# Set-up phase rescheduled: split key-weight load, image-key product through the state layout, later value turn and weight loads

A Trainium2 kernel in raw Bass, reviewed for correctness before it was run.

## The reference

~~~python
import numpy as np
import jax
import jax.numpy as jnp
def _softmax(x, axis=-1):
    return jax.nn.softmax(x, axis=axis)
def _gelu(x):
    return jax.nn.gelu(x, approximate=True)
def _silu(x):
    return jax.nn.silu(x)
def _sigmoid(x):
    return jax.nn.sigmoid(x)
def _layernorm(x, axis=-1, eps=1e-05):
    m = jnp.mean(x, axis=axis, keepdims=True)
    v = jnp.var(x, axis=axis, keepdims=True)
    return (x - m) / jnp.sqrt(v + eps)
def _scatter_add(tgt, idx, src, axis=0):
    return tgt.at[idx].add(src)
def _segment_sum(src, seg, n):
    return jax.ops.segment_sum(src, seg, n)
kernel_name = 'mk_cond_resid_d2_seqx_r2_710a6b'
def setup_inputs(seed: int=0):
    np.random.seed(seed)
    _w = jnp.asarray
    def _rec_inputs():
        import jax
        import jax.numpy as jnp
        _rk = jax.random.key(seed)
        x = -0.0002919 + 1 * jax.random.normal(jax.random.fold_in(_rk, 1), (8, 512, 512), jnp.float32)
        _lenS = 512 - jax.random.randint(jax.random.fold_in(_rk, 7), (8,), 0, max(1, 512 // 4) + 1, jnp.int32)
        _lenS2 = 512 - jax.random.randint(jax.random.fold_in(_rk, 8), (8,), 0, max(1, 512 // 4) + 1, jnp.int32)
        cond_1024 = 0.0061147 + 1.02565 * jax.random.normal(jax.random.fold_in(_rk, 11), (8, 512), jnp.float32)
        _validS = jnp.arange(512)[None, :] < _lenS[:, None]
        _validS2 = jnp.arange(512)[None, :] < _lenS2[:, None]
        _causal = jnp.tril(jnp.ones((512, 512), dtype=bool))
        mask_Bx1x1xS_ff0 = jnp.where(jnp.ones((8, 1, 1, 512), dtype=bool), 0.0, -1000000000.0).astype(jnp.float32)
        return (x, cond_1024, mask_Bx1x1xS_ff0)
    x, cond_1024, mask_Bx1x1xS_ff0 = _rec_inputs()
    def _L0_cond_setup():
        import jax, jax.numpy as jnp
        import numpy as np
        EMBED = 512
        HEADS = 16
        HDIM = EMBED // HEADS
        MASK_OUT = -10000.0
        def _split_heads(t):
            B, T, _ = t.shape
            return t.reshape(B, T, HEADS, HDIM).transpose(0, 2, 1, 3)
        key = jax.random.key(seed)
        ks = jax.random.split(key, 12)
        B, S = (4, 1023)
        scale = 0.02
        return {'word_hidden_states': jax.random.normal(ks[0], (B, S, EMBED), jnp.float32), 'image_hidden_states': jax.random.normal(ks[1], (B, EMBED), jnp.float32), 'attention_mask': jnp.zeros((B, 1, 1, S), jnp.float32), 'c_attn_w': jax.random.normal(ks[2], (EMBED, 3 * EMBED), jnp.float32) * scale, 'c_attn_b': jnp.zeros((3 * EMBED,), jnp.float32), 'c_proj_w': jax.random.normal(ks[3], (EMBED, EMBED), jnp.float32) * scale, 'c_proj_b': jnp.zeros((EMBED,), jnp.float32), 'uk_w': jax.random.normal(ks[4], (EMBED, EMBED), jnp.float32) * scale, 'uk_b': jnp.zeros((EMBED,), jnp.float32), 'uv_w': jax.random.normal(ks[5], (EMBED, EMBED), jnp.float32) * scale, 'uv_b': jnp.zeros((EMBED,), jnp.float32)}
    _L0_cond_all = _L0_cond_setup()
    _L0_cond_in = {k: v for k, v in _L0_cond_all.items() if k in ('c_attn_w', 'c_attn_b', 'c_proj_w', 'c_proj_b', 'uk_w', 'uk_b', 'uv_w', 'uv_b')}
    del _L0_cond_all
    def _L1_cond_setup():
        import jax, jax.numpy as jnp
        import numpy as np
        N, T, D, H = (64, 256, 512, 512)
        key = jax.random.key(seed)
        k1, k2, k3, k4 = jax.random.split(key, 4)
        x = jax.random.normal(k1, (N, T, D), dtype=jnp.float32)
        h0 = jax.random.normal(k2, (N, H), dtype=jnp.float32)
        Wx = jax.random.normal(k3, (D, H), dtype=jnp.float32) / np.sqrt(D)
        Wh = jax.random.normal(k4, (H, H), dtype=jnp.float32) / np.sqrt(H)
        b = jnp.zeros((H,), dtype=jnp.float32)
        return {'x': x, 'h0': h0, 'Wx': Wx, 'Wh': Wh, 'b': b}
    _L1_cond_all = _L1_cond_setup()
    _L1_cond_in = {k: v for k, v in _L1_cond_all.items() if k in ('Wx', 'Wh', 'b')}
    del _L1_cond_all
    return {'x': x, 'cond_1024': cond_1024, 'mask_Bx1x1xS_ff0': mask_Bx1x1xS_ff0, 'L0_cond_c_attn_w': _L0_cond_in['c_attn_w'], 'L0_cond_c_attn_b': _L0_cond_in['c_attn_b'], 'L0_cond_c_proj_w': _L0_cond_in['c_proj_w'], 'L0_cond_c_proj_b': _L0_cond_in['c_proj_b'], 'L0_cond_uk_w': _L0_cond_in['uk_w'], 'L0_cond_uk_b': _L0_cond_in['uk_b'], 'L0_cond_uv_w': _L0_cond_in['uv_w'], 'L0_cond_uv_b': _L0_cond_in['uv_b'], 'L1_cond_Wx': _L1_cond_in['Wx'], 'L1_cond_Wh': _L1_cond_in['Wh'], 'L1_cond_b': _L1_cond_in['b']}
def reference(x, cond_1024, mask_Bx1x1xS_ff0, L0_cond_c_attn_w, L0_cond_c_attn_b, L0_cond_c_proj_w, L0_cond_c_proj_b, L0_cond_uk_w, L0_cond_uk_b, L0_cond_uv_w, L0_cond_uv_b, L1_cond_Wx, L1_cond_Wh, L1_cond_b):
    import jax
    import jax.numpy as jnp
    def _L0_cond_ref(word_hidden_states, image_hidden_states, attention_mask, c_attn_w, c_attn_b, c_proj_w, c_proj_b, uk_w, uk_b, uv_w, uv_b):
        import jax, jax.numpy as jnp
        import numpy as np
        EMBED = 512
        HEADS = 16
        HDIM = EMBED // HEADS
        MASK_OUT = -10000.0
        def _split_heads(t):
            B, T, _ = t.shape
            return t.reshape(B, T, HEADS, HDIM).transpose(0, 2, 1, 3)
        B, S, _ = word_hidden_states.shape
        qkv = word_hidden_states @ c_attn_w + c_attn_b
        q_word, k_word, v_word = jnp.split(qkv, 3, axis=-1)
        img = image_hidden_states[:, None, :]
        k_img = img @ uk_w.T + uk_b
        v_img = img @ uv_w.T + uv_b
        k = jnp.concatenate([k_img, k_word], axis=1)
        v = jnp.concatenate([v_img, v_word], axis=1)
        q = _split_heads(q_word)
        k = _split_heads(k)
        v = _split_heads(v)
        scores = jnp.einsum('bhqd,bhkd->bhqk', q, k) / jnp.sqrt(jnp.float32(HDIM))
        qi = jnp.arange(S)[:, None]
        kj = jnp.arange(S + 1)[None, :]
        causal = kj <= qi + 1
        scores = jnp.where(causal[None, None], scores, jnp.float32(MASK_OUT))
        zero_col = jnp.zeros(attention_mask.shape[:-1] + (1,), attention_mask.dtype)
        mask = jnp.concatenate([zero_col, attention_mask], axis=-1)
        scores = scores + mask
        attn = jax.nn.softmax(scores, axis=-1)
        out = jnp.einsum('bhqk,bhkd->bhqd', attn, v)
        out = out.transpose(0, 2, 1, 3).reshape(B, S, EMBED)
        out = out @ c_proj_w + c_proj_b
        return out
    def _L1_cond_ref(x, h0, Wx, Wh, b):
        import jax, jax.numpy as jnp
        import numpy as np
        N, T, D, H = (64, 256, 512, 512)
        xw = jnp.einsum('ntd,dh->nth', x, Wx) + b
        def step(prev_h, xw_t):
            next_h = jnp.tanh(prev_h @ Wh + xw_t)
            return (next_h, next_h)
        _, hs = jax.lax.scan(step, h0, jnp.swapaxes(xw, 0, 1))
        return jnp.swapaxes(hs, 0, 1)
    x = x + _L0_cond_ref(x, cond_1024, mask_Bx1x1xS_ff0, L0_cond_c_attn_w, L0_cond_c_attn_b, L0_cond_c_proj_w, L0_cond_c_proj_b, L0_cond_uk_w, L0_cond_uk_b, L0_cond_uv_w, L0_cond_uv_b)
    x = x + _L1_cond_ref(x, cond_1024, L1_cond_Wx, L1_cond_Wh, L1_cond_b)
    return x
_drawn_inputs = setup_inputs
def setup_inputs(seed=0):
    import zlib
    import numpy as np
    out = dict(_drawn_inputs(seed))
    spreads = {'L0_cond_c_attn_b': (0.0, 0.1),
     'L0_cond_c_proj_b': (0.0, 0.1),
     'L0_cond_uk_b': (0.0, 2.0),
     'L0_cond_uv_b': (0.0, 0.8),
     'L1_cond_b': (0.0, 0.1)}
    factors = {'L0_cond_uk_w': 8.0, 'L0_cond_uv_w': 7.353}
    for name, (base, spread) in spreads.items():
        noise = np.random.default_rng([zlib.crc32(name.encode()), seed]).standard_normal(out[name].shape)
        drawn = base * np.exp(spread * noise) if base else spread * noise
        out[name] = jnp.asarray(drawn.astype(out[name].dtype))
    for name, factor in factors.items():
        out[name] = (out[name] * factor).astype(out[name].dtype)
    return out
~~~

## The kernel before

This version passed the check below.

Parts that the change does not touch are left out, as marked.

~~~python
from contextlib import ExitStack
import concourse.bass as bass
from concourse import mybir
P = 128
Q = 32
B = 8
S = 512
D = 512
H = 16
DH = D // H
C = D // P
HC = H // C
BLOCKS = S // P
PAIRS = B // 2
W = P // 2
PARTS = S // W
QUADS = 2
PAIRED = 2
TRIPS = PARTS * QUADS
UNITS = 2 * H
HEADS = TRIPS * UNITS
GROUPS = HEADS // HC
STEPS = W // QUADS
HALF = STEPS // 2
OUTS = S // HALF
SCALE = DH ** -0.5
ROOT = DH ** 0.5
BANK = 512
GROUP = 4
FIRST = S - W
PROBS = 5
TURNED = 6
ROOM = 2 * 2 * S
LOADS = 5
SPLIT_AT = (11, 11, 11, 11, 11, 11, 11, 11)
CHUNK_AT = (13, 13, 13, 13, 13, 13, 13, 13)
VTILES = 2
XTILES = 3
PACE = 0.7
TURN_LAG = 4
PV_LAG = 10
F32 = mybir.dt.float32
F32R = mybir.dt.float32r
ALU = mybir.AluOpType
ACT = mybir.ActivationFunctionType
AX = mybir.AxisListType
WEIGHT_LOADS = 16 * 2
SETUP_LOADS = 16 * 9
SPLITS = (0, 2, 4, 6, 1, 3, 5, 7)
LAGS = {
    "DVE": {"xsplit": 0.7, "k": 0.2, "v": 0.2, "imgscore": 0.2, "softmax": 0.2, "turn": 0.2, "imgprob": 0.0,
            "total": 0.5, "norm": 0.2, "attnlow": 0.9, "proj": 0.2, "step": 0.1, "hist": 0.8,
            "vimg": 0.2, "wproj": 0.8},
    "ACT": {"xsplit": 0.0, "q": 0.2, "softmax": 0.8, "turn": 0.2, "imgprob": 0.2, "imgturn": 0.2,
            "rowturn": 0.2, "norm": 0.6, "step": 0.5, "out": 0.2, "wproj": 0.0},
    "POOL": {"mskload": 0.9, "mskscale": 1.0, "vstore": 1.0, "out": 1.0, "k": 0.7, "vimg": 1.6},
    "SP": {"xload": 0.8, "vimgload": 0.9, "k": 0.7, "kqload": 0.8, "vload": 0.5},
}
DENSE_KINDS = ("vfirst", "q", "k", "v", "imgscore", "imgturn", "rowturn", "proj", "out")
def block_of(g):
    return g // QUADS
def keys(g):
    return W * (block_of(g) + 1)
def tiles_of(g):
    return -(-keys(g) // P)
def tile_places():
    places, at = [], 0
    for group in range(GROUPS):
        size = 2 * keys(group // 8)
        if at + size > ROOM:
            at = 0
        over = [m + 1 for m, (_, begin, width) in enumerate(places) if at < begin + width and begin < at + size]
        places.append((max(over + [group - LOADS + 1, 0]), at, size))
        at += size
    return places
PLACES = tile_places()
# ... lines 77 to 83 left out
V_LOADS = v_loads()
def main_order():
    out, seen, loads = [], set(), [("kqload", group, 0, 0.0) for group in range(GROUPS) if not PLACES[group][0]]
    loads += [("vload", group, 0, 0.0) for group in range(VTILES)]
    def emit(events):
        for event in events:
            out.append(event)
            seen.add(event[:3])
            for load in list(loads):
                trip, k = divmod(load[1], 8)
                if (("k", trip, k % C) if load[0] == "kqload" else ("vstore", trip, k // C)) in seen:
                    out.append(load)
                    loads.remove(load)
    def chunk(g, c):
        return [("q", g, c, 1.5), ("k", g, c, 1.5), ("imgscore", g, c, 0.5)]
    def values(g, e):
        return [("vfirst", g, e, 1.45), ("v", g, e, 1.45), ("vstore", g, e, 0.0)]
    def begin(g):
        return [("xsplit", g, k, 0.0) for k in range(2)]
    def finish(g):
        return ([("proj", g, c, 1.5) for c in range(C)] + [("xload", g + XTILES, 0, 0.0)] * (g + XTILES < TRIPS)
                + [("finished", g, 0, 0.0)])
    emit([("mskload", 0, 0, 0.0), ("mskload", 0, 1, 0.0), ("mskscale", 0, 0, 0.0), ("mskscale", 0, 1, 0.0)]
         + chunk(0, 0) + [("vimg", 0, 0, 3.7)] + chunk(0, 1) + chunk(0, 2) + [("xload", 1, 0, 0.0), ("xload", 2, 0, 0.0)])
    side, until = [], 0
    for u in range(HEADS + 2 * H):
        g, h = divmod(u, UNITS)
        block, h2 = divmod(u, H)
        if h == 0 and g < TRIPS:
            side, until = (chunk(g, 3) + values(g, 0) if g == 0 else []) + values(g, 1), 9 if g else 5
        if g == 0 and h in (5, 6, 7, 8):
            emit([("wproj", 0, h - 5, 0.0)])
        if u == 9:
            emit([("vimgload", 0, 0, 0.0)])
        if h == 10 and 0 < g <= TRIPS:
            side, until = finish(g - 1), 12
        if g + 1 < TRIPS and h == SPLIT_AT[block_of(g)]:
            emit(begin(g + 1))
        if g + 1 < TRIPS and h == CHUNK_AT[block_of(g)]:
            side += chunk(g + 1, 0) + chunk(g + 1, 1) + chunk(g + 1, 2) + values(g + 1, 0) + chunk(g + 1, 3)
            until = UNITS - 1
        if h2 == 8 and 0 < block <= 2 * TRIPS:
            emit([("norm", block - 1, 0, 0.9)])
            if block < 2 * TRIPS:
                emit([("vimgload", block // 2, block % 2, 0.0)])
        if h2 == 9 and 0 < block <= 2 * TRIPS:
            emit([("attnlow", block - 1, 0, 0.0)])
            if block + 1 < 2 * TRIPS:
                emit([("mskscale", (block + 1) // 2, (block + 1) % 2, 0.0)])
        if u >= PV_LAG and (u - PV_LAG) % HC == 0 and u - PV_LAG < HEADS:
            v = (u - PV_LAG) // HC
            if v + VTILES < GROUPS:
                loads.append(("vload", v + VTILES, 0, 0.0))
            emit([("pv", v, 0, 0.1 + 0.213 * keys(v // 8) / P)])
        if TURN_LAG <= u < HEADS + TURN_LAG:
            v = u - TURN_LAG
            emit([("turn", v, 0, 0.05 + 0.11 * tiles_of(v // UNITS))])
        if u < HEADS:
            if u % HC == 0:
                emit([("score", v, 0, 0.06 + 0.06 * keys(g) / P) for v in range(u, u + HC)])
            emit([("softmax", v, 0, 0.0) for v in ((u,), (u, u + 1), (u + 1,), ())[u % HC]])
            if u % HC == HC - 1:
                loads += [("kqload", group, 0, 0.0) for group in range(GROUPS) if PLACES[group][0] == u // HC + 1]
            if h2 == 15 and block + 2 < 2 * TRIPS:
                emit([("mskload", (block + 2) // 2, block % 2, 0.0)])
# ... lines 149 to 159 left out
def order():
# ... lines 161 to 177 left out
    def put(kind, g, i, w):
# ... lines 179 to 181 left out
        for name, lags in LAGS.items():
            if kind == "k" and name == ("POOL" if g == 0 else "SP"):
                continue
            if kind in lags or (name, kind, g) == ("ACT", "xsteps", 0):
                plan[name].append((clock + lags.get(kind, 0.0), kind, g, i))
    def step(t):
        if t % GROUP == 0 and t < FIRST:
            put("xsteps", t // GROUP, 0, 0.9)
# ... lines 190 to 207 left out
def attention_recurrence(nc, x, cond, mask, w_qkv, b_qk, b_v, w_proj, b_proj, uk_w, uk_b, uv_w, uv_b,
                         w_x, w_h, b_h, ident_in, causal_in, headmask_in, out):
    ORDER = order()
# ... lines 211 to 228 left out
    with ExitStack() as ctx:
        def sb(name, shape, dt=F32):
            return ctx.enter_context(nc.sbuf_tensor(name, shape, dt))
        def sem(name):
            return ctx.enter_context(nc.semaphore(name))
# ... lines 234 to 277 left out
        dense = [ctx.enter_context(nc.psum_tensor(f"dense{i}", [P, BANK], F32)) for i in range(2)]
        scores = [ctx.enter_context(nc.psum_tensor(f"scores{i}", [P, BANK], F32)) for i in range(HC)]
        pv = ctx.enter_context(nc.psum_tensor("pv", [P, BANK], F32))
        rec = ctx.enter_context(nc.psum_tensor("rec", [P, BANK], F32))
# ... lines 282 to 299 left out
        raw_qkv[1::2] = [probs[:].rearrange("p a n -> p (a n)")[:, 0:W2],
                         probs[:].rearrange("p a n -> p (a n)")[:, W2:2 * W2],
                         x1T[:].rearrange("p f t -> p (f t)")[:, 0:W2], vbuf[:, C * D:C * D + W2]]
        raw_proj = [x1_flat[:, D * (C + c):D * (C + c) + D] for c in range(C)]
        imgTx = rbc.rearrange("p f (b h) -> p f b h", b=B)
        pre_all = pre[:].rearrange("p f q -> p (f q)")
        diagonal = states[:, 1:1 + GROUP * (P + 1)].rearrange("p (s n) -> p s n", s=GROUP)[:, :, 0:P].rearrange(
            "p s (f b z) -> p f b s z", f=C, b=B)[:, :, :, :, 0]
        k_dram = nc.dram_tensor("k_dram", [B, C, P, S], F32, kind="Internal").ap()
        v_dram = nc.dram_tensor("v_dram", [B, S, D], F32, kind="Internal").ap()
        vimg_dram = nc.dram_tensor("vimg_dram", [B, H, D], F32, kind="Internal").ap()
        weights_loaded = sem("weights_loaded")
        qkv_loaded = [sem(f"qkv_loaded{i}") for i in range(2 * C)]
        proj_loaded = sem("proj_loaded")
        key_loaded = sem("key_loaded")
        value_loaded = sem("value_loaded")
        values_copied = sem("values_copied")
        high_ready = sem("high_ready")
        low_ready = sem("low_ready")
        setup_loaded = sem("setup_loaded")
        setup_turned = sem("setup_turned")
        setup_copied = sem("setup_copied")
        setup_product = sem("setup_product")
        zeroed = sem("zeroed")
        image_ready = sem("image_ready")
        kimg_ready = sem("kimg_ready")
        x_loaded = [[sem(f"x_loaded{i}_{k}") for k in range(2)] for i in range(XTILES)]
        msk_loaded = [sem(f"msk_loaded{e}") for e in range(2)]
        vimg_loaded = sem("vimg_loaded")
        vimg_stored = sem("vimg_stored")
        mask_scaled = sem("mask_scaled")
        mask_ready = sem("mask_ready")
        k_stored = [sem(f"k_stored{i}") for i in range(C)]
        k_stored_first = [sem(f"k_stored_first{i}") for i in range(C)]
        tile_loaded = [sem(f"tile_loaded{i}") for i in range(LOADS)]
        v_stored = [sem(f"v_stored{e}") for e in range(2)]
        v_loaded = [sem(f"v_loaded{i}") for i in range(VTILES)]
        dense_ready = sem("dense_ready")
# ... lines 338 to 383 left out
        def rec_bank(k):
            return scores[0] if k >= FIRST // GROUP and k % 2 == 0 else rec
        def state_tile(t):
            s = t % GROUP
            at = P * s if s < GROUP - 1 else P * s + GROUP
# ... lines 389 to 416 left out
                for pair in range(PAIRED):
                    eng.dma_start(xin[:, g % XTILES, pair, 2 * k:2 * k + 2, :].rearrange("p f (e t) -> p (f e) t", e=2),
                                  x[p // 2 * PAIRS + 2 * r + pair, :, 2 * k:2 * k + 2, :]
                                  .rearrange("p f (e t) -> p (f e) t", e=2)[:, :, W * (p % 2):W * (p % 2) + W]
                                  ).then_inc(x_loaded[g % XTILES][k], 16)
        def x_halves(g, k):
            return xin[:, g % XTILES, :, 2 * k:2 * k + 2, :].rearrange("p b f t -> p f b t")
        def in_pairs(ap):
            return ap.rearrange("p f (b t) -> p f b t", b=PAIRED)
        block = ctx.enter_context(nc.Block())
        @block.sync
        def _(sp):
            for tile, a in ((ident[:], ident_in), (cond_sb, cond), (uk_raw, uk_w)):
                sp.dma_start(tile, a).then_inc(key_loaded, 16)
            for n, i in enumerate(SPLITS):
                if n == C:
                    load_x(sp, 0)
                f, half = divmod(i, 2)
                sp.dma_start(raw_qkv[i], w_qkv[:, f, W2 * half:W2 * (half + 1)]).then_inc(qkv_loaded[i], 16)
            sp.dma_start(uv_raw, uv_w).then_inc(value_loaded, 16)
            for c in range(C):
                sp.dma_start(raw_proj[c], w_proj[:, c, :]).then_inc(proj_loaded, 16)
            for kind, g, i in ORDER["SP"]:
                p, r = divmod(g, QUADS)
                if kind == "xload":
                    if g >= XTILES:
                        wait_copied(sp, "proj", g - XTILES, C - 2)
                        wait_copied(sp, "proj", g - XTILES, C - 1)
                    load_x(sp, g)
                elif kind == "vimgload":
                    if (g, i) == (0, 0):
                        sp.wait_ge(vimg_stored, 16)
                    else:
                        sp.wait_ge(attn_summed, 2 * g + i)
                    sp.dma_start(vimg[:], vimg_dram[4 * r + 2 * i:4 * r + 2 * i + 2].rearrange("b h d -> (b h) d")
                                 ).then_inc(vimg_loaded, 16)
                elif kind == "k":
                    wait_copied(sp, kind, g, i)
                    store_keys(sp, g, i, k_stored_first[i])
                elif kind == "kqload":
                    trip, k = divmod(g, 8)
                    p, r = divmod(trip, QUADS)
                    e, c = divmod(k, C)
                    wait_stored(sp, trip, c)
                    if PLACES[g][0]:
                        sp.wait_ge(scores_ready, HC * PLACES[g][0])
                    sp.dma_start(heads_tile(g), k_dram[4 * r + 2 * e:4 * r + 2 * e + 2, c, :, 0:keys(trip)]
                                 .rearrange("b p t -> p b t")).then_inc(tile_loaded[g % LOADS], 16)
                elif kind == "vload":
                    trip, k = divmod(g, 8)
                    p, r = divmod(trip, QUADS)
                    e, c = divmod(k, C)
                    sp.wait_ge(v_stored[e], 32 * (trip + 1))
                    if g >= VTILES:
                        sp.wait_ge(pv_done, g - VTILES + 1)
                    whole, left = divmod(keys(trip), P)
                    for b in range(2):
                        mine = v_dram[4 * r + 2 * e + b, 0:keys(trip), P * c:P * c + P]
                        if whole:
                            sp.dma_start(vtile[g % VTILES][:, b, 0:whole, :],
                                         mine[0:P * whole].rearrange("(n q) d -> q n d", q=P)
                                         ).then_inc(v_loaded[g % VTILES], 16)
                        if left:
                            sp.dma_start(vtile[g % VTILES][0:left, b, whole, :], mine[P * whole:P * whole + left]
                                         ).then_inc(v_loaded[g % VTILES], 16)
        @block.gpsimd
        def _(pool):
            for tile, a in ((ukb[:], uk_b), (bqk[:], b_qk), (causal[0:W, :], causal_in[0:W, 0:W]), (causal[W:P, :], causal_in[W:P, W:P]),
                            (bproj[:], b_proj), (bx[:], b_h),
                            (uvb, uv_b.rearrange("(a n) -> a n", a=1).broadcast_to([P, D])), (headmask, headmask_in),
                            (bv[:], b_v.rearrange("(a n) -> a n", a=1).broadcast_to([P, D]))):
                pool.dma_start(tile, a).then_inc(setup_loaded, 16)
            pool.wait_ge(setup_loaded, SETUP_LOADS)
            for kind, g, i in ORDER["POOL"]:
                p, r = divmod(g, QUADS)
                if kind == "mskload":
                    if g == 0:
                        pool.wait_ge(low_ready, C)
                    else:
                        pool.wait_ge(shifted_ready, UNITS * (g - 1) + H * (i + 1))
                    for b in range(2):
                        pool.dma_start(msk[W * b:W * b + W, i, 0:keys(g)],
                                       mask[4 * r + 2 * i + b, 0, 0:1, 0:keys(g)].broadcast_to([W, keys(g)])
                                       ).then_inc(msk_loaded[i], 16)
                elif kind == "vimg":
                    pool.wait_ge(image_ready, 2)
                    pool.dma_start(vimg_dram.rearrange("b h d -> (b h) d"), vimg_heads).then_inc(vimg_stored, 16)
                    for tile, w in ((wx, w_x), (wh, w_h)):
                        pool.dma_start(tile[:], w).then_inc(weights_loaded, 16)
                elif kind == "mskscale":
                    pool.wait_ge(msk_loaded[i], 32 * (g + 1))
                    pool.tensor_scalar(msk[:, i, 0:keys(g)], msk[:, i, 0:keys(g)], ROOT, None,
                                       ALU.mult).then_inc(mask_scaled, 1)
                    pool.wait_ge(mask_scaled, 2 * g + i + 1)
                    pool.tensor_tensor(msk[:, i, W * p:W * (p + 1)], msk[:, i, W * p:W * (p + 1)],
                                       causal[:], ALU.add).then_inc(mask_ready, 1)
                elif kind == "k":
                    wait_copied(pool, kind, g, i)
                    store_keys(pool, g, i, k_stored[i])
                elif kind == "vstore":
                    wait_copied(pool, "v", g, i)
                    for b in range(2):
                        pool.dma_start(v_dram[4 * r + 2 * i + b, W * p:W * p + W, :], vnew[W * b:W * b + W, i, :]
                                       ).then_inc(v_stored[i], 16)
                elif kind == "out":
                    wait_copied(pool, "out", g, 0)
                    pool.dma_start(out[:, g * HALF:(g + 1) * HALF, :], outs[:]).then_inc(out_stored, 16)
            pool.wait_ge(out_stored, 16 * OUTS)
            for e in range(2):
                pool.wait_ge(v_stored[e], 32 * TRIPS)
            pool.wait_ge(vimg_stored, 16)
        @block.scalar
        def _(act):
            def high_qkv(i):
                f, half = divmod(i, 2)
                act.wait_ge(qkv_loaded[i], 16)
                act.copy(wqkv_hi[:, f, W2 * half:W2 * (half + 1)], raw_qkv[i]).then_inc(high_ready, 1)
            for i in SPLITS[0:C]:
                high_qkv(i)
            for k in range(2):
                act.wait_ge(x_loaded[0][k], 32)
                act.copy(in_pairs(xT_hi[:, 2 * k:2 * k + 2, :]), x_halves(0, k)).then_inc(xT_high, 1)
            for i in SPLITS[C:2 * C]:
                high_qkv(i)
            for f, d in enumerate(scores):
                act.wait_ge(setup_turned, C + 2 + f)
                act.copy(wh[:, f, :], d[:, :]).then_inc(values_copied, 1)
            act.wait_ge(setup_loaded, SETUP_LOADS)
            def set_bias(k):
                if k == FIRST // GROUP:
                    act.wait_ge(shifted_ready, HEADS)
                act.copy(rec_bank(k)[:, 0:P], bxrows[:]).then_inc(bias_set, 1)
            for kind, g, i in ORDER["ACT"]:
                if kind == "xsplit":
                    act.wait_ge(x_loaded[g % XTILES][i], 32 * (g // XTILES + 1))
                    wait_dense(act, "v", g - 1, 1)
                    act.copy(in_pairs(xT_hi[:, 2 * i:2 * i + 2, :]), x_halves(g, i)).then_inc(xT_high, 1)
                elif kind == "q":
                    wait_dense(act, kind, g, i)
                    act.activation(q[:, g % 2, i, :], bank(kind, g, i)[:, 0:2 * P], ACT.Identity,
                                   bias=bqk[:, 0, i:i + 1]).then_inc(copied(kind, g, i), 1)
                elif kind == "softmax":
                    trip, u = divmod(g, UNITS)
                    n = keys(trip)
                    e, h = divmod(u, H)
                    act.wait_ge(shifted_ready, g + 1)
                    act.activation(probs[:, g % PROBS, 0:n], probs[:, g % PROBS, 0:n], ACT.Exp, scale=-1.0,
                                   bias=nmax[:, e, h:h + 1], accum_out=rowsum[:, e, h:h + 1]).then_inc(probs_ready, 1)
                elif kind == "turn" and g % 2:
                    n = P * tiles_of(g // UNITS)
                    rows = slice(0, min(P, keys(g // UNITS)))
                    act.wait_ge(turned_ready, g + 1)
                    if g >= TURNED:
                        act.wait_ge(pv_done, (g - TURNED) // HC + 1)
                    act.copy(probsT[rows, g % TURNED, 0:n], bank(kind, g, 0)[rows, 0:n]).then_inc(copied(kind, g, 0), 1)
                elif kind == "wproj":
                    act.wait_ge(proj_loaded, 16 * C)
                    act.copy(wproj_hi[:, i, :], raw_proj[i]).then_inc(high_ready, 1)
                elif kind == "imgprob":
                    e = g % 2
# ... lines 577 to 580 left out
                elif kind == "imgturn":
                    wait_dense(act, kind, g, 0)
                    if g:
                        act.wait_ge(attn_summed, g)
                    act.copy(pimgT[:], bank(kind, g, 0)[0:2 * H, 0:P]).then_inc(copied(kind, g, 0), 1)
                elif kind == "rowturn":
                    wait_dense(act, kind, g, 0)
                    act.copy(spread[:, 1, :], bank(kind, g, 0)[:, :]).then_inc(copied(kind, g, 0), 1)
                elif kind == "norm":
                    for k, mine in enumerate(halves(g % 2)):
                        act.wait_ge(attn_ready, 2 * g + k + 1)
                        act.copy(attnT_hi[mine], x1T[mine]).then_inc(attn_high, 1)
                elif kind == "xsteps":
                    act.wait_ge(bank_marked, 1)
# ... lines 595 to 602 left out
                elif kind == "step":
# ... lines 604 to 609 left out
                    act.activation(state_cells(g), pre[:].rearrange("p f (b z) -> p f b z", z=GROUP)[:, :, :, s],
                                   ACT.Tanh).then_inc(h_ready, 1)
                    if s == GROUP - 1 and FIRST - 1 <= g < S - 1 - GROUP:
                        set_bias(k + 2)
        @block.vector
        def _(dve):
            def low_qkv(n):
# ... lines 617 to 619 left out
                dve.tensor_tensor(wqkv_lo[:, f, part], raw_qkv[SPLITS[n]], wqkv_hi[:, f, part].bitcast(F32), ALU.subtract
                                  ).then_inc(low_ready, 1)
            dve.memset(states[:], 0.0).then_inc(zeroed, 1)
            dve.memset(kimg[:], 0.0).then_inc(zeroed, 1)
            dve.memset(pimg[:], 0.0).then_inc(zeroed, 1)
            dve.wait_ge(zeroed, 3)
            dve.wait_ge(setup_turned, 1)
            dve.tensor_copy(imgT[:], pv[:, 0:C * B].rearrange("p (f b) -> p f b", f=C)).then_inc(setup_copied, 1)
            dve.tensor_copy(state_cells(-1), pv[:, 0:C * B].rearrange("p (f b) -> p f b", f=C)).then_inc(h_ready, 1)
            for f, d in enumerate(scores):
                dve.wait_ge(setup_turned, 2 + f)
                dve.tensor_copy(wx[:, f, :], d[:, :]).then_inc(setup_copied, 1)
            dve.wait_ge(setup_copied, 1)
            dve.tensor_copy(imgTx, imgT[:].unsqueeze(3).broadcast_to([P, C, B, H])).then_inc(setup_copied, 1)
            for n in range(C):
                low_qkv(n)
            for k in range(2):
                half = slice(2 * k, 2 * k + 2)
                dve.wait_ge(xT_high, k + 1)
                dve.tensor_tensor(in_pairs(xT_lo[:, half, :]), x_halves(0, k), in_pairs(xT_hi[:, half, :].bitcast(F32)),
                                  ALU.subtract).then_inc(xT_low, 1)
            dve.wait_ge(setup_loaded, SETUP_LOADS)
            dve.wait_ge(setup_product, 1)
            for j in range(HC):
                rows = slice(Q * j, Q * j + Q)
                dve.tensor_tensor(kimg[rows, :, :, j], rec[rows, 0:C * B].rearrange("p (c b) -> p c b", c=C),
                                  ukb[rows, :].unsqueeze(2).broadcast_to([Q, C, B]), ALU.add).then_inc(kimg_ready, 1)
            dve.wait_ge(kimg_ready, HC)
            dve.tensor_scalar(kimg[:], kimg[:], -SCALE, None, ALU.mult).then_inc(kimg_ready, 1)
            for n in range(C, 2 * C):
                low_qkv(n)
            for kind, g, i in ORDER["DVE"]:
                if kind == "xsplit":
                    half = slice(2 * i, 2 * i + 2)
                    dve.wait_ge(xT_high, 2 * g + i + 1)
                    dve.tensor_tensor(in_pairs(xT_lo[:, half, :]), x_halves(g, i), in_pairs(xT_hi[:, half, :].bitcast(F32)),
                                      ALU.subtract).then_inc(xT_low, 1)
                elif kind == "vimg":
                    dve.wait_ge(setup_product, 2)
                    dve.tensor_tensor(vimg_all, scores[0][:, :], uvb, ALU.add).then_inc(image_ready, 1)
                    dve.wait_ge(image_ready, 1)
                    dve.tensor_tensor(vimg_heads, vimg_all, headmask, ALU.mult).then_inc(image_ready, 1)
                elif kind == "wproj":
                    dve.wait_ge(high_ready, 2 * C + i + 1)
                    dve.tensor_tensor(wproj_lo[:, i, :], raw_proj[i], wproj_hi[:, i, :].bitcast(F32), ALU.subtract
                                      ).then_inc(low_ready, 1)
                    if i == C - 1:
                        dve.tensor_copy(pre[:], bx[:].unsqueeze(2).broadcast_to([P, C, Q])).then_inc(bx_spread, 1)
                        dve.wait_ge(bx_spread, 1)
                        dve.transpose(bxrows[:], pre_all).then_inc(bx_turned, 1)
                elif kind == "k":
                    wait_dense(dve, kind, g, i)
# ... lines 672 to 701 left out
                elif kind == "turn" and g % 2 == 0:
# ... lines 703 to 705 left out
                    if g >= TURNED:
                        dve.wait_ge(pv_done, (g - TURNED) // HC + 1)
                    dve.tensor_copy(probsT[rows, g % TURNED, 0:n], bank(kind, g, 0)[rows, 0:n]).then_inc(copied(kind, g, 0), 1)
                elif kind == "imgprob":
                    e = g % 2
# ... lines 711 to 726 left out
                elif kind == "norm":
                    dve.wait_ge(attn_summed, g + 1)
                    wait_copied(dve, "rowturn", g, 0)
                    for mine in halves(g % 2):
                        chunks = mine[1]
                        dve.tensor_tensor(x1T[mine], pv[:, :].rearrange("p (c q) -> p c q", c=C)[:, chunks, :],
                                          rbc[:, chunks, :], ALU.mult).then_inc(attn_ready, 1)
                elif kind == "attnlow":
                    for k, mine in enumerate(halves(g % 2)):
                        dve.wait_ge(attn_high, 2 * g + k + 1)
                        dve.tensor_tensor(attnT_lo[mine], x1T[mine], attnT_hi[mine].bitcast(F32),
                                          ALU.subtract).then_inc(attn_split, 1)
                elif kind == "proj":
# ... lines 740 to 749 left out
                    last.then_inc(copied(kind, g, i), 1)
                elif kind == "step":
                    dve.wait_ge(rec_ready, g + 1)
                    dve.transpose(pre_all, rec_bank(g // GROUP)[:, 0:P]).then_inc(pre_ready, 1)
                elif kind == "hist":
                    dve.wait_ge(h_ready, GROUP * (g + 1) + 1)
                    o, at = divmod(GROUP * g, HALF)
                    if at == 0 and o > 1:
                        wait_dense(dve, "out", o - 2, 0)
                    dve.tensor_tensor(hist[:, o % 2, :, :, at:at + GROUP], diagonal,
                                      x1_group(g).rearrange("p f (b s) -> p f b s", s=GROUP), ALU.add
                                      ).then_inc(hist_kept, 1)
        @block.tensor
        def _(pe):
            pe.wait_ge(key_loaded, 48)
            for f in range(C):
                last = pe.transpose(pv[:, B * f:B * f + B], cond_sb[:, P * f:P * f + P], ident[0:B, 0:B])
            last.then_inc(setup_turned, 1)
            for f, d in enumerate(scores):
                for o in range(C):
                    last = pe.transpose(d[:, P * o:P * o + P], uk_raw[:, o, P * f:P * f + P], ident[:])
                last.then_inc(setup_turned, 1)
            pe.wait_ge(setup_copied, 1 + C)
            for c in range(C):
                for f in range(C):
                    last = pe.matmul(rec[:, B * c:B * c + B], wx[:, f, P * c:P * c + P], imgT[:, f, :],
                                     start=f == 0, stop=f == C - 1)
            last.then_inc(setup_product, 1)
            pe.wait_ge(value_loaded, 16)
            for f, d in enumerate(scores):
                for o in range(C):
                    last = pe.transpose(d[:, P * o:P * o + P], uv_raw[:, o, P * f:P * f + P], ident[:])
                last.then_inc(setup_turned, 1)
            for kind, g, i in ORDER["PE"]:
                if kind == "vfirst":
                    wait_bank(pe, "v", g, i)
                elif kind in DENSE_KINDS:
                    if kind != "v":
                        wait_bank(pe, kind, g, i)
                    d = bank(kind, g, i)
                if kind in ("q", "k"):
                    if (kind, g, i) == ("q", 0, 0):
                        pe.wait_ge(low_ready, C)
                    elif (kind, g, i) == ("k", 0, 2):
                        pe.wait_ge(low_ready, 2 * C)
                    w0 = D * (kind == "k") + P * i
                    for f in range(C):
                        if kind == "q" and i == 0 and f % 2 == 0:
                            pe.wait_ge(xT_low, 2 * g + f // 2 + 1)
                        last = split_product(d[:, 0:2 * P], wqkv_hi[:, f, w0:w0 + P], wqkv_lo[:, f, w0:w0 + P],
                                             xT_hi[:, f, :], xT_lo[:, f, :], f == 0, f == C - 1)
                    last.then_inc(dense_ready, 1)
                elif kind in ("vfirst", "v"):
                    mine = slice(P * i, P * i + P)
                    for f in range(C // 2) if kind == "vfirst" else range(C // 2, C):
                        last = split_product(bank("v", g, i)[:, :], xT_hi[:, f, mine], xT_lo[:, f, mine],
                                             wqkv_hi[:, f, 2 * D:3 * D], wqkv_lo[:, f, 2 * D:3 * D],
                                             f == 0, f == C - 1)
                    if kind == "v":
                        last.then_inc(dense_ready, 1)
                elif kind == "vimg":
                    pe.wait_ge(values_copied, C)
                    pe.wait_ge(setup_copied, 2 + C)
                    for f in range(C):
                        last = pe.matmul(scores[0][:, :], rbc[:, f, :], wh[:, f, :], start=f == 0, stop=f == C - 1)
                    last.then_inc(setup_product, 1)
                elif kind == "imgscore":
                    if (g, i) == (0, 0):
                        pe.wait_ge(kimg_ready, HC + 1)
                    wait_copied(pe, "q", g, i)
                    r = g % QUADS
                    for e in range(2):
                        for b in range(2):
                            n = 2 * e + b
                            last = pe.matmul(d[W * b:W * b + W, HC * e:HC * e + HC], q[:, g % 2, i, W * n:W * n + W],
                                             kimg[:, i, 4 * r + n, :], start=True, stop=True, skip_group_check=True)
                    last.then_inc(dense_ready, 1)
                elif kind == "score":
# ... lines 828 to 837 left out
                    if g >= HC:
                        pe.wait_ge(shifted_ready, g - HC + 1)
                    rows = slice(Q * j, Q * j + Q)
                    for b in range(2):
                        at = W * (2 * e + b)
# ... lines 843 to 871 left out
                elif kind == "imgturn":
                    pe.wait_ge(pimg_ready, 2 * g + 2)
                    pe.transpose(d[0:2 * H, 0:P], pimg[:, g % 2, :], ident[:]).then_inc(dense_ready, 1)
                elif kind == "rowturn":
                    pe.wait_ge(rinv_ready, g + 1)
# ... lines 877 to 887 left out
                elif kind == "proj":
                    if g == 0 and i == 0:
                        pe.wait_ge(low_ready, 3 * C)
                    if i == 0:
                        pe.wait_ge(attn_split, 4 * g + 4)
# ... lines 893 to 897 left out
                elif kind in ("xsteps", "xpart"):
                    if g == 0:
                        pe.wait_ge(weights_loaded, WEIGHT_LOADS)
                        wait_bank(pe, "xsteps", 0, 0)
                        pe.transpose(rec[:, 0:P], ident[:], ident[:]).then_inc(bank_marked, 1)
                    if g % (W // GROUP) == 0 and i == 0:
                        trip = g // (W // GROUP) * QUADS + QUADS - 1
# ... lines 905 to 912 left out
                elif kind == "step":
                    if g == 0:
                        pe.wait_ge(zeroed, 3)
                    pe.wait_ge(h_ready, g + 1)
                    for f in range(C):
                        for j in range(C):
# ... lines 919 to 928 left out
def kernel(x, cond_1024, mask_Bx1x1xS_ff0, L0_cond_c_attn_w, L0_cond_c_attn_b, L0_cond_c_proj_w,
# ... lines 930 to 963 left out
    aps = {name: nc.dram_tensor(name, a.shape, mybir.dt.from_np(a.dtype), kind="ExternalInput").ap()
           for name, a in arrays.items()}
    out = nc.dram_tensor("out", (B, S, D), F32, kind="ExternalOutput").ap()
# ... lines 967 to 969 left out
~~~

## The change

The change shortens the time before the first attention chunk. The `uk_w` load is cut into two column halves so that TensorE can begin its transposes while the second half is still arriving. The image-key product takes the recurrence's form, with the state tile stationary, `wx` moving, and a 32×32 VectorE transpose afterwards. The `uv` transposes, the projection weights, the recurrence weights and the second and third x tiles move out of the start-up path to later places in the schedule.

~~~diff
--- before.py
+++ after.py
@@ -51,11 +51,12 @@
     "DVE": {"xsplit": 0.7, "k": 0.2, "v": 0.2, "imgscore": 0.2, "softmax": 0.2, "turn": 0.2, "imgprob": 0.0,
             "total": 0.5, "norm": 0.2, "attnlow": 0.9, "proj": 0.2, "step": 0.1, "hist": 0.8,
             "vimg": 0.2, "wproj": 0.8},
     "ACT": {"xsplit": 0.0, "q": 0.2, "softmax": 0.8, "turn": 0.2, "imgprob": 0.2, "imgturn": 0.2,
-            "rowturn": 0.2, "norm": 0.6, "step": 0.5, "out": 0.2, "wproj": 0.0},
-    "POOL": {"mskload": 0.9, "mskscale": 1.0, "vstore": 1.0, "out": 1.0, "k": 0.7, "vimg": 1.6},
-    "SP": {"xload": 0.8, "vimgload": 0.9, "k": 0.7, "kqload": 0.8, "vload": 0.5},
+            "rowturn": 0.2, "norm": 0.6, "step": 0.5, "out": 0.2, "wproj": 0.0, "uvturn": 0.2},
+    "POOL": {"mskload": 0.9, "mskscale": 1.0, "vstore": 1.0, "out": 1.0, "k": 0.7, "vimg": 1.6,
+             "weights": 0.0},
+    "SP": {"wpload": 0.0, "xload": 0.8, "vimgload": 0.9, "k": 0.7, "kqload": 0.8, "vload": 0.5},
 }
 DENSE_KINDS = ("vfirst", "q", "k", "v", "imgscore", "imgturn", "rowturn", "proj", "out")
 def block_of(g):
     return g // QUADS
@@ -103,17 +104,25 @@
     def finish(g):
         return ([("proj", g, c, 1.5) for c in range(C)] + [("xload", g + XTILES, 0, 0.0)] * (g + XTILES < TRIPS)
                 + [("finished", g, 0, 0.0)])
     emit([("mskload", 0, 0, 0.0), ("mskload", 0, 1, 0.0), ("mskscale", 0, 0, 0.0), ("mskscale", 0, 1, 0.0)]
-         + chunk(0, 0) + [("vimg", 0, 0, 3.7)] + chunk(0, 1) + chunk(0, 2) + [("xload", 1, 0, 0.0), ("xload", 2, 0, 0.0)])
+         + chunk(0, 0)[0:2] + [("uvturn", 0, 0, 3.6)] + chunk(0, 0)[2:] + [("vimg", 0, 0, 3.7)] + chunk(0, 1) + chunk(0, 2))
     side, until = [], 0
     for u in range(HEADS + 2 * H):
         g, h = divmod(u, UNITS)
         block, h2 = divmod(u, H)
         if h == 0 and g < TRIPS:
             side, until = (chunk(g, 3) + values(g, 0) if g == 0 else []) + values(g, 1), 9 if g else 5
-        if g == 0 and h in (5, 6, 7, 8):
-            emit([("wproj", 0, h - 5, 0.0)])
+        if u == 3:
+            emit([("xload", 1, 0, 0.0)])
+        if u == 12:
+            emit([("wpload", 0, 0, 0.0)])
+        if u == 14:
+            emit([("xload", 2, 0, 0.0)])
+        if u == 20:
+            emit([("weights", 0, 0, 0.0)])
+        if g == 0 and h in (24, 25, 26, 27):
+            emit([("wproj", 0, h - 24, 0.0)])
         if u == 9:
             emit([("vimgload", 0, 0, 0.0)])
         if h == 10 and 0 < g <= TRIPS:
             side, until = finish(g - 1), 12
@@ -321,8 +330,9 @@
         setup_copied = sem("setup_copied")
         setup_product = sem("setup_product")
         zeroed = sem("zeroed")
         image_ready = sem("image_ready")
+        image_turned = sem("image_turned")
         kimg_ready = sem("kimg_ready")
         x_loaded = [[sem(f"x_loaded{i}_{k}") for k in range(2)] for i in range(XTILES)]
         msk_loaded = [sem(f"msk_loaded{e}") for e in range(2)]
         vimg_loaded = sem("vimg_loaded")
@@ -425,21 +435,26 @@
             return ap.rearrange("p f (b t) -> p f b t", b=PAIRED)
         block = ctx.enter_context(nc.Block())
         @block.sync
         def _(sp):
-            for tile, a in ((ident[:], ident_in), (cond_sb, cond), (uk_raw, uk_w)):
+            for tile, a in ((ident[:], ident_in), (cond_sb, cond), (uk_raw[:, :, 0:D // 2], uk_w[:, :, 0:D // 2]),
+                            (uk_raw[:, :, D // 2:D], uk_w[:, :, D // 2:D])):
                 sp.dma_start(tile, a).then_inc(key_loaded, 16)
             for n, i in enumerate(SPLITS):
                 if n == C:
                     load_x(sp, 0)
+                    sp.dma_start(uv_raw, uv_w).then_inc(value_loaded, 16)
                 f, half = divmod(i, 2)
                 sp.dma_start(raw_qkv[i], w_qkv[:, f, W2 * half:W2 * (half + 1)]).then_inc(qkv_loaded[i], 16)
-            sp.dma_start(uv_raw, uv_w).then_inc(value_loaded, 16)
-            for c in range(C):
-                sp.dma_start(raw_proj[c], w_proj[:, c, :]).then_inc(proj_loaded, 16)
             for kind, g, i in ORDER["SP"]:
                 p, r = divmod(g, QUADS)
-                if kind == "xload":
+                if kind == "wpload":
+                    sp.wait_ge(low_ready, 2 * C)
+                    for c in range(C):
+                        sp.dma_start(raw_proj[c], w_proj[:, c, :]).then_inc(proj_loaded, 16)
+                elif kind == "xload":
+                    if g == 1:
+                        sp.wait_ge(low_ready, C)
                     if g >= XTILES:
                         wait_copied(sp, "proj", g - XTILES, C - 2)
                         wait_copied(sp, "proj", g - XTILES, C - 1)
                     load_x(sp, g)
@@ -500,8 +515,10 @@
                                        ).then_inc(msk_loaded[i], 16)
                 elif kind == "vimg":
                     pool.wait_ge(image_ready, 2)
                     pool.dma_start(vimg_dram.rearrange("b h d -> (b h) d"), vimg_heads).then_inc(vimg_stored, 16)
+                elif kind == "weights":
+                    pool.wait_ge(setup_product, 2)
                     for tile, w in ((wx, w_x), (wh, w_h)):
                         pool.dma_start(tile[:], w).then_inc(weights_loaded, 16)
                 elif kind == "mskscale":
                     pool.wait_ge(msk_loaded[i], 32 * (g + 1))
@@ -537,11 +554,8 @@
                 act.wait_ge(x_loaded[0][k], 32)
                 act.copy(in_pairs(xT_hi[:, 2 * k:2 * k + 2, :]), x_halves(0, k)).then_inc(xT_high, 1)
             for i in SPLITS[C:2 * C]:
                 high_qkv(i)
-            for f, d in enumerate(scores):
-                act.wait_ge(setup_turned, C + 2 + f)
-                act.copy(wh[:, f, :], d[:, :]).then_inc(values_copied, 1)
             act.wait_ge(setup_loaded, SETUP_LOADS)
             def set_bias(k):
                 if k == FIRST // GROUP:
                     act.wait_ge(shifted_ready, HEADS)
@@ -550,8 +564,12 @@
                 if kind == "xsplit":
                     act.wait_ge(x_loaded[g % XTILES][i], 32 * (g // XTILES + 1))
                     wait_dense(act, "v", g - 1, 1)
                     act.copy(in_pairs(xT_hi[:, 2 * i:2 * i + 2, :]), x_halves(g, i)).then_inc(xT_high, 1)
+                elif kind == "uvturn":
+                    for f, d in enumerate(scores):
+                        act.wait_ge(setup_turned, C + 2 + f)
+                        act.copy(wh[:, f, :], d[:, :]).then_inc(values_copied, 1)
                 elif kind == "q":
                     wait_dense(act, kind, g, i)
                     act.activation(q[:, g % 2, i, :], bank(kind, g, i)[:, 0:2 * P], ACT.Identity,
                                    bias=bqk[:, 0, i:i + 1]).then_inc(copied(kind, g, i), 1)
@@ -639,11 +657,13 @@
                 dve.tensor_tensor(in_pairs(xT_lo[:, half, :]), x_halves(0, k), in_pairs(xT_hi[:, half, :].bitcast(F32)),
                                   ALU.subtract).then_inc(xT_low, 1)
             dve.wait_ge(setup_loaded, SETUP_LOADS)
             dve.wait_ge(setup_product, 1)
+            dve.transpose(pre_all, rec[:, 0:P]).then_inc(image_turned, 1)
+            dve.wait_ge(image_turned, 1)
             for j in range(HC):
                 rows = slice(Q * j, Q * j + Q)
-                dve.tensor_tensor(kimg[rows, :, :, j], rec[rows, 0:C * B].rearrange("p (c b) -> p c b", c=C),
+                dve.tensor_tensor(kimg[rows, :, :, j], pre[rows].rearrange("p f (b z) -> p f b z", z=GROUP)[:, :, :, 0],
                                   ukb[rows, :].unsqueeze(2).broadcast_to([Q, C, B]), ALU.add).then_inc(kimg_ready, 1)
             dve.wait_ge(kimg_ready, HC)
             dve.tensor_scalar(kimg[:], kimg[:], -SCALE, None, ALU.mult).then_inc(kimg_ready, 1)
             for n in range(C, 2 * C):
@@ -760,27 +780,26 @@
                                       x1_group(g).rearrange("p f (b s) -> p f b s", s=GROUP), ALU.add
                                       ).then_inc(hist_kept, 1)
         @block.tensor
         def _(pe):
-            pe.wait_ge(key_loaded, 48)
+            pe.wait_ge(key_loaded, 32)
             for f in range(C):
                 last = pe.transpose(pv[:, B * f:B * f + B], cond_sb[:, P * f:P * f + P], ident[0:B, 0:B])
             last.then_inc(setup_turned, 1)
             for f, d in enumerate(scores):
+                if f % 2 == 0:
+                    pe.wait_ge(key_loaded, 48 + 8 * f)
                 for o in range(C):
                     last = pe.transpose(d[:, P * o:P * o + P], uk_raw[:, o, P * f:P * f + P], ident[:])
                 last.then_inc(setup_turned, 1)
             pe.wait_ge(setup_copied, 1 + C)
-            for c in range(C):
-                for f in range(C):
-                    last = pe.matmul(rec[:, B * c:B * c + B], wx[:, f, P * c:P * c + P], imgT[:, f, :],
-                                     start=f == 0, stop=f == C - 1)
+            pe.wait_ge(h_ready, 1)
+            for f in range(C):
+                for j in range(C):
+                    last = pe.matmul(rec[Q * j:Q * j + Q, 0:P], state_tile(-1)[:, f, :],
+                                     wx[:, f, :].rearrange("p (a j c) -> p a j c", a=C, j=C)[:, :, j, :],
+                                     start=f == 0, stop=f == C - 1, skip_group_check=True)
             last.then_inc(setup_product, 1)
-            pe.wait_ge(value_loaded, 16)
-            for f, d in enumerate(scores):
-                for o in range(C):
-                    last = pe.transpose(d[:, P * o:P * o + P], uv_raw[:, o, P * f:P * f + P], ident[:])
-                last.then_inc(setup_turned, 1)
             for kind, g, i in ORDER["PE"]:
                 if kind == "vfirst":
                     wait_bank(pe, "v", g, i)
                 elif kind in DENSE_KINDS:
@@ -806,8 +825,14 @@
                                              wqkv_hi[:, f, 2 * D:3 * D], wqkv_lo[:, f, 2 * D:3 * D],
                                              f == 0, f == C - 1)
                     if kind == "v":
                         last.then_inc(dense_ready, 1)
+                elif kind == "uvturn":
+                    pe.wait_ge(value_loaded, 16)
+                    for f, d in enumerate(scores):
+                        for o in range(C):
+                            last = pe.transpose(d[:, P * o:P * o + P], uv_raw[:, o, P * f:P * f + P], ident[:])
+                        last.then_inc(setup_turned, 1)
                 elif kind == "vimg":
                     pe.wait_ge(values_copied, C)
                     pe.wait_ge(setup_copied, 2 + C)
                     for f in range(C):
~~~

## The check

The check is the build for the chip, then a run in the instruction-level simulator with its race detector on. The run must end, and the outputs must be finite and agree with the reference within bounds. The ways it can end:

A. it passes
B. a data race: two accesses to the same memory (SBUF, PSUM or DRAM) that nothing orders, a PSUM bank conflict among them
C. a semaphore race: a wait that different increments can meet, or an increment or clear that is not ordered with a wait and can change what the wait sees
D. deadlock or hang: instructions wait on each other for ever, whether the build finds the cycle, the simulator stops, or the run times out
E. NaN or inf turns up in an output or on the way
F. wrong values: finite, but they differ from the reference by more than the check allows
G. a read of memory that was never written or still holds another tile's data, or an access out of bounds
H. the build refuses the kernel: no space, an operand or instruction that the hardware rules do not allow, or a check of the builder such as low-precision accumulation
I. the chip stops the program with an error

## The review, before the run

**Key load, `key_loaded` (least trusted).** SP issues four DMAs back to back on this one semaphore: `ident`, `cond_sb`, and the two halves of `uk_raw`. Each adds 16, so the total is 64. Nothing waits between the issues.

PE now waits three times:
- `pe.wait_ge(key_loaded, 32)` is meant to mean that `ident` and `cond` have landed.
- `48 + 8 * f` gives 48 at f=0, meant to mean that the first `uk` half has landed.
- At f=2 it gives 64, the whole total.

Only the wait at 64 is tied to definite transfers. 32 can be reached by `ident` plus a `uk` half while `cond_sb` is still being written, or by a mixture of partial engine increments. 48 can be reached without the first `uk` half.

The Trainium skill's page "DMA: Bandwidth & Descriptors" says that completion is not FIFO per issuing engine, and that DMAs in flight on one semaphore can fill each other's count. SP issue order therefore does not help. `cond_sb` also spans few partitions, so its split over engines differs from that of the 128-partition loads.

The old code waited for 48 of 48, which was sound. The rest of the kernel avoids partial waits. `qkv_loaded` has one semaphore per piece and `x_loaded` has one per half. Each `wproj` waits for all `16 * C` of `proj_loaded`. A race detector should object to the wait at 32 or 48.

**Image-key product.** `state_tile(-1)` has s=3 and starts at 388. The cells 1+129·3+4k then fall on z=0, and the other columns are zero from the memset. `pe.wait_ge(h_ready, 1)` follows the DVE copy, which itself follows `zeroed >= 3`.

The output lands at partition 32j+(b,z), column 32a+c. The 32×32 transpose puts it at partition 32j+c, `pre[:, a, (b z)]`. That is feature 128a+32j+c, as the old `rec` layout had it. Each j opens its group in its own quadrant of the bank, so no start flag clears another group. All of `rec[:, 0:P]` is written before it is read.

**`pre` and `rec` reuse.** `image_turned` orders the transpose before the `kimg` adds. `kimg_ready >= HC` orders those adds before `pre` is refilled from `bx`. PE waits `kimg_ready, HC + 1` long before `rec` is marked for the recurrence.

**`scores` banks in `uvturn`.** PE already waited `setup_copied, 1 + C`, so the DVE reads are over. ACT waits `setup_turned` from C+2 to 2C+1, which matches 1+C+C increments. `vimg` waits `values_copied, C`. The PE and ACT orders agree, with no cycle.

**`uv_raw` storage.** The value turn now follows `k(0,0)` on PE. `kqload` of group 0 depends only on the stored key. If `uv_raw` shares the head-tile ring, that load could overwrite it before the transposes read it. The alias is in lines not shown. Storage in the value tiles would be safe, because `vload` follows `v(0,·)`.

**Wx/wh reload.** `pool.wait_ge(setup_product, 2)` follows both products that read them. `weights_loaded` still totals 32.

**Projection weights.** `wpload` waits `low_ready, 2 * C`, which DVE supplies before its scheduled loop. ACT waits 64 of 64. DVE waits `high_ready` 2C+i+1. PE waits `low_ready, 3 * C` before the first projection at about u=42, after `wproj` at 24–27.

**x loads.** Tile 1 is emitted at u=3 and used at u=11. Tile 2 is emitted at u=14 and used at u=43. Both are later than before, behind the SP key stores. No cycle is visible.

**Shapes and numerics.** The two `uk` halves cover f=0,1 and f=2,3 exactly. Both SBUF inputs of the `kimg` add start in the same quadrant. The arithmetic is the same fp32 sum.

Chances: A 20%, B 13%, C 58%, D 2%, E 1%, F 2%, G 2%, H 2%, I 0%.

Forecast: C

## The result

The version failed with a semaphore race.

~~~text
SemaphoreRace: PE (I-10761) waits for semaphore $110 key_loaded >= 32, which can be met by SP (I-52) (incremented it to 16), SP (I-53) (incremented it to 32) and also by SP (I-54) (incremented it to 48), SP (I-55) (incremented it to 64): on hardware the wait may pass after either.
~~~

## The repair

A later version passed the same check. Against the failing version:

~~~diff
--- before.py
+++ after.py
@@ -326,18 +326,19 @@
         high_ready = sem("high_ready")
         low_ready = sem("low_ready")
         setup_loaded = sem("setup_loaded")
         setup_turned = sem("setup_turned")
         setup_copied = sem("setup_copied")
         setup_product = sem("setup_product")
         zeroed = sem("zeroed")
         image_ready = sem("image_ready")
         image_turned = sem("image_turned")
+        uk_loaded = [sem(f"uk_loaded{k}") for k in range(2)]
         kimg_ready = sem("kimg_ready")
         x_loaded = [[sem(f"x_loaded{i}_{k}") for k in range(2)] for i in range(XTILES)]
         msk_loaded = [sem(f"msk_loaded{e}") for e in range(2)]
         vimg_loaded = sem("vimg_loaded")
         vimg_stored = sem("vimg_stored")
         mask_scaled = sem("mask_scaled")
         mask_ready = sem("mask_ready")
         k_stored = [sem(f"k_stored{i}") for i in range(C)]
         k_stored_first = [sem(f"k_stored_first{i}") for i in range(C)]
@@ -430,21 +431,23 @@
                                   .rearrange("p f (e t) -> p (f e) t", e=2)[:, :, W * (p % 2):W * (p % 2) + W]
                                   ).then_inc(x_loaded[g % XTILES][k], 16)
         def x_halves(g, k):
             return xin[:, g % XTILES, :, 2 * k:2 * k + 2, :].rearrange("p b f t -> p f b t")
         def in_pairs(ap):
             return ap.rearrange("p f (b t) -> p f b t", b=PAIRED)
         block = ctx.enter_context(nc.Block())
         @block.sync
         def _(sp):
-            for tile, a in ((ident[:], ident_in), (cond_sb, cond), (uk_raw[:, :, 0:D // 2], uk_w[:, :, 0:D // 2]),
-                            (uk_raw[:, :, D // 2:D], uk_w[:, :, D // 2:D])):
+            for tile, a in ((ident[:], ident_in), (cond_sb, cond)):
                 sp.dma_start(tile, a).then_inc(key_loaded, 16)
+            for k in range(2):
+                half = slice(D // 2 * k, D // 2 * (k + 1))
+                sp.dma_start(uk_raw[:, :, half], uk_w[:, :, half]).then_inc(uk_loaded[k], 16)
             for n, i in enumerate(SPLITS):
                 if n == C:
                     load_x(sp, 0)
                     sp.dma_start(uv_raw, uv_w).then_inc(value_loaded, 16)
                 f, half = divmod(i, 2)
                 sp.dma_start(raw_qkv[i], w_qkv[:, f, W2 * half:W2 * (half + 1)]).then_inc(qkv_loaded[i], 16)
             for kind, g, i in ORDER["SP"]:
                 p, r = divmod(g, QUADS)
                 if kind == "wpload":
@@ -781,19 +784,19 @@
                                       ).then_inc(hist_kept, 1)
         @block.tensor
         def _(pe):
             pe.wait_ge(key_loaded, 32)
             for f in range(C):
                 last = pe.transpose(pv[:, B * f:B * f + B], cond_sb[:, P * f:P * f + P], ident[0:B, 0:B])
             last.then_inc(setup_turned, 1)
             for f, d in enumerate(scores):
                 if f % 2 == 0:
-                    pe.wait_ge(key_loaded, 48 + 8 * f)
+                    pe.wait_ge(uk_loaded[f // 2], 16)
                 for o in range(C):
                     last = pe.transpose(d[:, P * o:P * o + P], uk_raw[:, o, P * f:P * f + P], ident[:])
                 last.then_inc(setup_turned, 1)
             pe.wait_ge(setup_copied, 1 + C)
             pe.wait_ge(h_ready, 1)
             for f in range(C):
                 for j in range(C):
                     last = pe.matmul(rec[Q * j:Q * j + Q, 0:P], state_tile(-1)[:, f, :],
                                      wx[:, f, :].rearrange("p (a j c) -> p a j c", a=C, j=C)[:, :, j, :],
~~~

## Which parts matter

Each of these was run through the same check:

- only the part of the repair at lines 335 to 335 (from `kimg_ready = sem("kimg_ready")`) of the failing version: failed with a semaphore race, as before
- the repair without its part at lines 439 to 442 (from `for tile, a in ((ident[:], ident_in), (cond_sb, cond), (uk_raw[:, :, 0`) of the failing version: failed with a semaphore race, as before
- the repair without its part at lines 790 to 790 (from `pe.wait_ge(key_loaded, 48 + 8 * f)`) of the failing version: deadlocked ("DeadlockException: Deadlock detected! / simulate(): machine quiescent with 61 timeline(s) still parked — deadlock: /   core 0 I-10766: parked on DeviceAcquire { device: Engine { engine: PE, component: WAIT_STAGE }, role: OTHER, parts: DeviceParts { mask: 65535, mode: 0 } }")

## Why

The fault is one semaphore shared by four transfers in flight, with waits below their total. SP issues `ident`, `cond_sb` and the two halves of `uk_raw` in one loop. Each ends in `.then_inc(key_loaded, 16)`, and no wait stands between the issues. The total is 4 × 16 = 64.

PE first executes `pe.wait_ge(key_loaded, 32)`, then transposes `cond_sb` against `ident[0:B, 0:B]`. That wait needs the first two transfers. The count 32 names no transfers, though. Any two transfers' increments add up to it, and so can partial increments from three or four of them.

The message says this. The wait for 32 is meant to be met by I-52 (to 16) and I-53 (to 32). It can also be met by I-54 (to 48) and I-55 (to 64), which are the two further increments in SP's issue order. The order of issue on SP is not an order of completion.

The version before was sound here. It had three DMAs on `key_loaded` and PE waited for 48, which was their whole total. The change split one DMA into two and also split the single wait into waits for 32, 48 and 64. Only 64 is the total.

The repair has three parts. `uk_loaded` declares one semaphore per half. On SP, the halves now increment `uk_loaded[k]`, which leaves only `ident` and `cond_sb` on `key_loaded`. On PE, `48 + 8 * f` becomes `pe.wait_ge(uk_loaded[f // 2], 16)`. The line that the tool named, the wait for 32, stays as written. It becomes right because 32 is now the whole total of `key_loaded`, and each 16 on `uk_loaded[k]` is the whole total of one DMA.

This cures the fault rather than silencing the check. Each wait now passes only when every transfer counted on its semaphore is complete.

The runs of parts agree:
- The declaration alone leaves four increments on `key_loaded`, and the race stays.
- The repair without the SP part also leaves four increments there, so the wait for 32 fails as before.
- The repair without the PE part deadlocks. In PE's code order the wait for 32 comes first and can pass. The waiter is the later `pe.wait_ge(key_loaded, 48 + 8 * f)` at f = 0, which asks for 48. On SP, only the two DMAs of the first loop now increment `key_loaded`, so it stops at 32. No printed line supplies the missing 16. The message itself names only I-10766 and PE's wait stage, so the semaphore is read from the code.

The SP and PE parts are therefore both needed, and the declaration serves them.

The rest of the change is untouched by the repair and passes with it: the image-key product through `state_tile(-1)`, the `image_turned` transpose, `uvturn`, `wpload`, `weights` and the moved x loads.

The evidence does not settle whether the wait for 48 would have been reported by itself. The arithmetic is the same: four transfers share the semaphore and 48 is not their total. The tool printed only the wait for 32, and no run isolates the other.

## On a chip

Probably yes, though no chip run is shown: the Trainium skill's page "DMA: Bandwidth & Descriptors" says that completion is not FIFO per issuing engine and that DMAs in flight on one semaphore can fill each other's count. `cond_sb` spans 8 partitions, so by that page's rule it uses at most 8 of the 16 engines and the issuing sequencer posts the other increments at once. With the 16 of `ident` and the increments of the `uk_raw` halves from engines that carry no part of `cond_sb`, the count can reach 32 while `cond_sb` is still landing, so PE could transpose stale condition data into the bank that feeds `imgT` and the first state, giving wrong values without an error.

## The review in hindsight

The forecast was right, and the step that decided it was the count of increments against waits on `key_loaded`. The review set the four DMAs, total 64, against the waits for 32, 48 and 64, and concluded: "Only the wait at 64 is tied to definite transfers." It refused to take SP's issue order as completion order, and it compared the old 48-of-48 wait, which was sound. The tool named the wait for 32, one of the two that the review singled out.

The doubt over the storage of `uv_raw` was left open because the alias is in lines not printed. The repaired version keeps that placement and passes, so the check does not bear the doubt out.

## What to carry to other kernels

When one DMA is split in two so that a consumer can start early, give each piece that is waited for separately its own semaphore. On a semaphore shared by DMAs issued with no wait between them, only a wait for the full total of all of them identifies which data has landed; issue order on one queue does not. After moving increments to a new semaphore, recount every wait left on the old one, since a wait above its new total never passes.
